# A change to a kernel

A Trainium2 kernel in raw Bass. Each change is traced through the code before it is run; then its result is given, and at the end why.

## The inputs

From the reference program:

~~~python
kernel_name = 'mk_gnn_resnorm_d1_gnn_r8_9e3543'
~~~

The reference program's inputs, by name, type and shape:

~~~text
x: float32 [384, 1024]
src: int32 [6144]
dst: int32 [6144]
edge_type_5: int32 [6144]
L0_gnn_edge_type_weights: float32 [4]
L0_gnn_wq: float32 [1024, 1024]
L0_gnn_bq: float32 [1024]
L0_gnn_wk: float32 [1024, 1024]
L0_gnn_bk: float32 [1024]
L0_gnn_wv: float32 [1024, 1024]
L0_gnn_bv: float32 [1024]
L0_gnn_wiq: float32 [1024, 1024]
L0_gnn_biq: float32 [1024]
L0_gnn_wik: float32 [1024, 1024]
L0_gnn_bik: float32 [1024]
L0_gnn_wiv: float32 [1024, 1024]
L0_gnn_biv: float32 [1024]
L0_gnn_wo: float32 [1024, 1024]
L0_gnn_bo: float32 [1024]
~~~

## The kernel

This version passes the check below. Parts that the changes do not touch are left out, as marked.

~~~python
from contextlib import ExitStack
import concourse.bass as bass
import numpy as np
from concourse import mybir
F32 = mybir.dt.float32
F32R = mybir.dt.float32r
BF16 = mybir.dt.bfloat16
FP16 = mybir.dt.float16
I32 = mybir.dt.int32
ACT = mybir.ActivationFunctionType
ALU = mybir.AluOpType
AX_X = mybir.AxisListType.X
ds = bass.ds
P = 128
N = 384
NT = N // P
F = 1024
KT = F // P
HEADS = 16
D = F // HEADS
PAIRS = HEADS // 2
HALF = 512
ETYPES = 4
LN_EPS = 1e-5
E = 6144
CHUNKS = E // P
GC = 8
GROUPS = CHUNKS // GC
GE = GC * P
WC = 4
WINDOWS = CHUNKS // WC
BEYOND = float(1 << 18)
RING = 4
L1_TILES = 3 * KT
IV_TILE = L1_TILES
PAIR_TILE = IV_TILE + KT
WO_TILE = PAIR_TILE + 2 * PAIRS
TILES = WO_TILE + KT
LAST_TILES = TILES - RING
SCORE_PLACE = 3
VALUE_PLACE = 3
LEAD = 2
POOL_TILE = PAIR_TILE + LEAD
FIRST_TILES = 2
WARM_UP = 9
START = N + FIRST_TILES * P
HALVES = (slice(0, HALF), slice(HALF, F))
V2_PIECES = [[(2 * n + h, HALVES[h]) for h in range(2)] for n in range(NT)]
OUT_PIECES = [[(6, HALVES[0]), (7, HALVES[1])], [(4, HALVES[0]), (1, HALVES[1])],
              [(3, HALVES[0]), (5, slice(HALF, F - HALF // 2)), (2, slice(F - HALF // 2, F))]]
NEG = -3.0e38
UP = float(1 << 15)
SCALE = 1.0 / 8.0
def gnn_layer(nc, start, x_rows, weights, bias_cols, bias_rows, edge_weights, edge_cols, edge_rows,
              key_rows, mask_cells, out):
    with ExitStack() as ctx:
        def sb(name, shape, dt):
            return ctx.enter_context(nc.sbuf_tensor(name, shape, dt))
        def sem(name):
            return ctx.enter_context(nc.semaphore(name))
        x_hi, x_lo = sb("x_hi", [P, KT, N], F32R), sb("x_lo", [P, KT, N], F32R)
        att_hi, att_lo = x_hi, x_lo
# ... lines 63 to 65 left out
        q_lo, k_lo = h_lo[:, V0:V0 + 2, :], h_lo[:, V0 + 2:V0 + 4, :]
        w_raw = sb("w_raw", [P, RING, F], F32)
        w_hi, w_lo = sb("w_hi", [P, RING, F], F32R), sb("w_lo", [P, RING, F], F32R)
        shared = sb("shared", [P, NT * F + 2 * NT * N], F32)
        v2_flat = shared[:, 0:NT * F]
        v2 = v2_flat.rearrange("p (n f) -> p n f", n=NT)
        vp = sb("vp", [P, 2, NT, 2, 3 * D], BF16)
        v_rest = sb("v_rest", [P, NT, P], F32)
        probs_flat = shared[:, NT * F:NT * F + 2 * NT * N]
        probs = probs_flat.rearrange("p (a n) -> p a n", n=N)
        mask = sb("mask", [P, NT, N], F32)
        ident = sb("ident", [P, P], F32)
        res = sb("res", [P, NT, F], F32)
        scratch = sb("scratch", [P, 3 * 2 * NT * N // 2], F32)
# ... lines 80 to 91 left out
        turned_hi, turned_lo = (p.rearrange("p (h b m q) -> p h b m q", h=2, b=NT, m=NT) for p in planes[1:])
        bcol = sb("bcol", [P, L1_TILES + 2 * PAIRS], F32)
        neg_max, row_sum, row_inv = (sb(n, [P, 2 * NT], F32) for n in ("neg_max", "row_sum", "row_inv"))
        downs = sb("downs", [P, NT], F32)
        stats = sb("stats", [P, NT, 18], F32)
        mean_var = sb("mean_var", [P, NT, 2], F32)
        std = sb("std", [P, NT], F32)
        rstd, shift = sb("rstd", [P, NT], F32), sb("shift", [P, NT], F32)
        h_hi_flat, h_lo_flat = (h[:, :, :].rearrange("p b n -> p (b n)") for h in (h_hi, h_lo))
        plane_lo = [probs_flat[:, 0:NT * N // 2].bitcast(FP16).rearrange("p (b n) -> p b n", b=NT),
                    sb("plane_lo_odd", [P, NT, N], FP16)]
        def w_part(t, s, cols):
            if isinstance(t, int) and t >= LAST_TILES:
                place = slice((t - LAST_TILES) * F + cols.start, (t - LAST_TILES) * F + cols.stop)
                return h_hi_flat[:, place], h_lo_flat[:, place]
            return w_hi[:, s, cols], w_lo[:, s, cols]
        def start_raw(k):
            return shared[:, START * k:START * (k + 1)]
        def x_raw(k):
            return start_raw(k)[:, 0:N]
        def first_raw(k):
            return start_raw(k)[:, N:START].rearrange("p (t c) -> p t c", t=FIRST_TILES)
        def first_part(w, k):
            return w[:, 0:FIRST_TILES, k * P:(k + 1) * P]
# ... lines 116 to 118 left out
        later = res_flat[:, 0:WC * P // 2].bitcast(BF16)
        unread = res_flat[:, GE:2 * GE].bitcast(mybir.dt.uint8).rearrange("p (s e) -> p s e", s=8)
        ew, ew_abs, ew_exp, ew_ln, ew_pos, soft = (
            sb(n, [P, ETYPES], F32) for n in ("ew", "ew_abs", "ew_exp", "ew_ln", "ew_pos", "soft"))
        bank = [ctx.enter_context(nc.psum_tensor(f"bank{i}", [P, HALF], F32)) for i in range(8)]
        acc = bank[6:8]
        layer_acc = bank[4:8]
        score_bank = bank[0:6]
        ROW_TILES = (0, 2, 4, 1, 3, 5)
        att_bank = bank[0]
        def v_pair(a):
            return v2[:, :, ds(a * P, P)].rearrange("p n (h d) -> p n h d", h=2)
        def v_part(par, z):
            return vp[:, par, :, :, z * D:(z + 1) * D]
        raw_loaded = [sem(f"raw_loaded{s}") for s in range(RING)]
        start_loaded = [sem(f"start_loaded{k}") for k in range(KT)]
        small_loaded = sem("small_loaded")
        edges_loaded = sem("edges_loaded")
        scratch_stored = sem("scratch_stored")
        table_made, table_filled = sem("table_made"), sem("table_filled")
# ... lines 139 to 153 left out
        acc_free = sem("acc_free")
        consts = sem("consts")
        consts_dve = sem("consts_dve")
        edge_prep = sem("edge_prep")
        softplus_ln = sem("softplus_ln")
        v2_acc, v2_ready = sem("v2_acc"), sem("v2_ready")
        vp_hi_done, vp_done = sem("vp_hi_done"), sem("vp_done")
        scores_seen = sem("scores_seen")
        scores_ready, masked, exp_done = (sem(n) for n in ("scores_ready", "masked", "exp_done"))
        pv_done = sem("pv_done")
        v_step = sem("v_step")
        inv_ready, plane_hi_done, plane_lo_done = (
            sem(n) for n in ("inv_ready", "plane_hi_done", "plane_lo_done"))
        turned_hi_landed, turned_lo_landed = (
            [sem(f"{n}{h}") for h in range(2)] for n in ("turned_hi_landed", "turned_lo_landed"))
        att_hi_done, att_lo_done = sem("att_hi_done"), sem("att_lo_done")
        res_ready = sem("res_ready")
# ... lines 171 to 178 left out
        def _(sp):
            def ring_tile(s):
                sp.dma_start(w_raw[:, s, :], weights[s, :, :]).then_inc(raw_loaded[s], 16)
            def load_tile(t, s):
                sp.wait_ge(w_hi_done, t - RING + 1)
                if t - RING >= POOL_TILE:
                    sp.wait_ge(w_lo_pool, t - RING + 1 - POOL_TILE)
                else:
                    sp.wait_ge(w_lo_dve, t - RING + 1)
                sp.dma_start(w_raw[:, s, :], weights[ds(t, 1), :, :].rearrange("a p n -> (a p) n"))\
                  .then_inc(raw_loaded[s], 16)
            def load_rows(g, slot):
                sp.dma_start(keyb[:, slot, :], key_rows[ds(g, 1), :].to_broadcast([P, GE]))\
                  .then_inc(rows_loaded, 16)
            def start_block(k):
                sp.dma_start(start_raw(k), start[k, :, :]).then_inc(start_loaded[k], 16)
            def third_tile(h):
                sp.dma_start(w_raw[:, FIRST_TILES, HALVES[h]], weights[FIRST_TILES, :, HALVES[h]])\
                  .then_inc((third_half_loaded, raw_loaded[FIRST_TILES])[h], 16)
# ... lines 198 to 224 left out
            def turn(a, h):
                if a:
                    sp.wait_ge(pv_done, NT * a)
                sp.wait_ge(plane_hi_done, 2 * NT * a + NT * (h + 1))
                sp.dma_start_transpose(turned_hi[:, h, :, :, :].rearrange("p b m q -> p (b m) q"),
                                       plane_hi[:, h, :, :].rearrange("p b n -> p (b n)"))\
                  .then_inc(turned_hi_landed[h], 16)
                sp.wait_ge(plane_lo_done, 2 * NT * a + NT * (h + 1))
                sp.dma_start_transpose(turned_lo[:, h, :, :, :].rearrange("p b m q -> p (b m) q"),
                                       plane_lo[h].rearrange("p b n -> p (b n)"))\
                  .then_inc(turned_lo_landed[h], 16)
# ... lines 236 to 252 left out
            for n in range(NT):
                for h, half in enumerate(HALVES):
                    if n < NT - 1:
                        sp.wait_ge(out_act, 2 * n + h + 1)
                    else:
                        sp.wait_ge((out_dve, out_act)[h], (1, 2 * n + 1)[h])
                    sp.dma_start(out[n * P:(n + 1) * P, half], res[:, n, half]).then_inc(stored, 16)
            sp.wait_ge(stored, 16 * 2 * NT)
        @block.gpsimd
        def _(pool):
            nc.gpsimd.memset(later[:, :], 1.0).then_inc(pool_step, 1)
            nc.gpsimd.memset(ident[:, :], 0.0).then_inc(pool_step, 1)
            pool.wait_ge(pool_step, 2)
            nc.gpsimd.affine_select(out=later[:, :], in_=later[:, :], compare_op=ALU.is_gt, fill=0.0, base=0,
                                    pattern=[[1, WC * P]], channel_multiplier=-1).then_inc(consts, 1)
            nc.gpsimd.affine_select(out=ident[:, :], in_=ident[:, :], compare_op=ALU.not_equal, fill=1.0, base=0,
                                    pattern=[[1, P]], channel_multiplier=-1).then_inc(consts, 1)
            def low_part(t, s):
                pool.wait_ge(w_hi_done, t + 1)
                cols = slice(0, F)
                hi, lo = w_part(t, s, cols)
                nc.gpsimd.tensor_tensor(lo, w_raw[:, s, cols], hi.bitcast(F32), ALU.subtract)\
                    .then_inc(w_lo_pool, 1)
            def low_halves(t, s):
                pool.wait_ge(w_hi_done, t + 1)
                for h, cols in enumerate(HALVES):
                    hi, lo = w_part(t, s, cols)
                    nc.gpsimd.tensor_tensor(lo, w_raw[:, s, cols], hi.bitcast(F32), ALU.subtract)\
                        .then_inc((left_lo_pool, w_lo_pool)[h], 1)
            def v_low(a, par):
                if not (isinstance(a, int) and a == 0):
                    pool.wait_ge(vp_done, a)
                pool.wait_ge(vp_hi_done, a + 1)
                for n in range(NT):
                    ins = nc.gpsimd.tensor_tensor(v_rest[:, n, :].rearrange("p (h d) -> p h d", h=2),
                                                  v_pair(a)[:, n, :, :], v_part(par, 0)[:, n, :, :], ALU.subtract)
                ins.then_inc(v_step, 1)
                rest = v_rest[:, :, :].rearrange("p n (h d) -> p (n h) d", h=2)
                middle, low = (v_part(par, z).rearrange("p n h d -> p (n h) d") for z in (1, 2))
                pool.wait_ge(v_step, 3 * a + 1)
                nc.gpsimd.sem_inc(v_step, 1)
                nc.gpsimd.tensor_copy(middle, rest).then_inc(v_step, 1)
                pool.wait_ge(v_step, 3 * a + 3)
                nc.gpsimd.tensor_tensor(low, rest, middle, ALU.subtract).then_inc(vp_done, 1)
            pool.wait_ge(table_filled, 16)
            pool.wait_ge(values_ready, 1)
            for w in range(WINDOWS):
                if w % (GC // WC) == 0:
                    pool.wait_ge(cells_ready, w // (GC // WC) + 1)
                if w:
                    pool.wait_ge(cells_stored, 16 * WC * w)
                for c in range(WC * w, WC * (w + 1)):
                    nc.gpsimd.indirect_dma_start(
                        out=mask_cells, out_offset=bass.IndirectOffsetOnAxis(ap=cell[:, c:c + 1], axis=0),
                        in_=cell_value[:, c:c + 1], in_offset=None, bounds_check=N * N - 1, oob_is_err=False)\
                        .then_inc(cells_stored, 16)
            pool.wait_ge(cells_stored, 16 * CHUNKS)
            pool.dma_start(mask[:, :, :], mask_cells.rearrange("(t p n) a -> p t (n a)", t=NT, p=P))\
                .then_inc(mask_loaded, 16)
            def step(j, par):
                t = PAIR_TILE + 2 * j
                s0 = (2 * par + LEAD) % RING
                low_part(t + LEAD, s0)
                if isinstance(j, int) and j == 0:
                    pool.wait_ge(res_loaded, 16)
                    pool.wait_ge(bo_loaded, 16)
                    for n in range(NT):
                        nc.gpsimd.tensor_tensor(res[:, n, :], res[:, n, :], bo_row, ALU.add).then_inc(res_ready, 1)
                if not (isinstance(j, int) and j < 1):
                    v_low(j - 1, 1 - par)
                    pool.wait_ge(plane_lo_done, 2 * NT * j)
                if isinstance(j, int) and j == PAIRS - 1:
                    low_halves(t + LEAD + 1, s0 + 1)
                else:
                    low_part(t + LEAD + 1, s0 + 1)
            step(0, 0)
            step(1, 1)
            with pool.Fori(1, PAIRS // 2 - 1) as jj:
                step(2 * jj, 0)
                step(2 * jj + 1, 1)
            step(PAIRS - 2, 0)
            step(PAIRS - 1, 1)
            low_part(WO_TILE + 2, 2)
            v_low(PAIRS - 1, 1)
            pool.wait_ge(plane_lo_done, 2 * NT * PAIRS)
            low_part(WO_TILE + 3, 3)
            for i in range(RING):
                low_part(LAST_TILES + i, i)
        @block.scalar
        def _(act):
            act.dma_start(x_raw(0), start[0, :, 0:N]).then_inc(start_loaded[0], 16)
            for k in (2, 4):
                act.dma_start(start_raw(k), start[k, :, :]).then_inc(start_loaded[k], 16)
            act.wait_ge(consts_dve, 1)
            nc.scalar.activation(std[:, 0:1], zeros[:, 0:1], ACT.Copy)
            def high_part(t, s, raws):
                act.wait_ge(raw_loaded[s], 16 * (raws - 1 if s < FIRST_TILES else raws))
                nc.scalar.activation(w_part(t, s, slice(0, F))[0], w_raw[:, s, :], ACT.Copy).then_inc(w_hi_done, 1)
            def split(t, s, raws):
                act.wait_ge(tile_done, t - RING + 1)
                high_part(t, s, raws)
            def start_high(k):
                act.wait_ge(start_loaded[k] if k else first_w_loaded, 16)
                nc.scalar.activation(first_part(w_hi, k), first_raw(k), ACT.Copy)\
                    .then_inc(*((first_hi, 1) if k < KT - 1 else (w_hi_done, FIRST_TILES)))
                act.wait_ge(start_loaded[k], 16)
                nc.scalar.activation(x_hi[:, k, :], x_raw(k), ACT.Copy).then_inc(x_hi_done, 1)
            def third_high(h):
                act.wait_ge((third_half_loaded, raw_loaded[FIRST_TILES])[h], 16)
                nc.scalar.activation(w_hi[:, FIRST_TILES, HALVES[h]], w_raw[:, FIRST_TILES, HALVES[h]], ACT.Copy)\
                    .then_inc((third_half_hi, w_hi_done)[h], 1)
# ... lines 364 to 370 left out
            nc.scalar.activation(ew_exp[:, :], ew_abs[:, :], ACT.Exp, scale=-1.0).then_inc(act_step, 1)
            act.wait_ge(act_step, 2)
            nc.scalar.activation(ew_ln[:, :], ew_exp[:, :], ACT.Ln, bias=1.0).then_inc(softplus_ln, 1)
            def group(g, first=False):
                for s in range(RING):
                    t = RING * g + s
                    if not (first and s == 0):
                        high_part(t + LEAD, (s + LEAD) % RING, g + 1 + (s + LEAD) // RING)
                    act.wait_ge(tile_done, t + 1)
                    nc.scalar.activation(h_hi[:, ds(t, 1), :].rearrange("p a n -> p (a n)"), layer_acc[s][:, 0:N],
                                         ACT.Identity, bias=bcol[:, ds(t, 1)]).then_inc(acc_hi, 1)
            group(0, first=True)
            with act.Fori(1, GROUPS) as g:
                group(g)
            for t in range(IV_TILE, PAIR_TILE):
                split(t + LEAD, (t + LEAD) % RING, (t + LEAD) // RING + 1)
                if t == IV_TILE + RING:
                    nc.scalar.activation(ew_abs[:, 0:1], zeros[:, 0:1], ACT.Exp)
            def evacuate(t, u, slot, which):
                act.wait_ge(tile_done, t + 1)
                nc.scalar.activation((q_hi, k_hi)[which][:, slot, :], acc[which][:, 0:N],
                                     ACT.Identity, bias=bcol[:, ds(u, 1)]).then_inc(pair_hi, 1)
            def att_high(a):
                act.wait_ge(pv_done, NT * a + NT)
                nc.scalar.activation(att_hi[:, ds(a, 1), :].rearrange("p a n -> p (a n)"), att_bank[:, 0:N],
                                     ACT.Copy, scale=1.0 / UP).then_inc(att_hi_done, 1)
            def v_high(a, par):
                nc.scalar.activation(v_part(par, 0), v_pair(a), ACT.Copy).then_inc(vp_hi_done, 1)
            def exps(a, places):
                for place in places:
                    act.wait_ge(masked, 2 * NT * a + (place + 1))
                    nc.scalar.activation(probs[:, place, :], probs[:, place, :], ACT.Exp,
                                         bias=neg_max[:, place:place + 1], scale=-1.0,
                                         accum_out=row_sum[:, place:place + 1]).then_inc(exp_done, 1)
            def high_planes(a, places):
                for place in places:
                    h, b = divmod(place, NT)
                    if b == 0:
                        if not (isinstance(a, int) and a == 0):
                            act.wait_ge(turned_hi_landed[h], 16 * a)
                        act.wait_ge(inv_ready, 2 * a + (h + 1))
                    nc.scalar.activation(plane_hi[:, h, b, :], probs[:, place, :], ACT.Copy,
                                         scale=row_inv[:, place:place + 1]).then_inc(plane_hi_done, 1)
            def softmax(a, q_tile=None, k_tile=None):
                exps(a, range(0, 4))
                if q_tile is not None:
                    evacuate(*q_tile)
                high_planes(a, (0,))
                exps(a, (4,))
                high_planes(a, (1,))
                exps(a, (5,))
                high_planes(a, range(2, 4))
                if k_tile is not None:
                    evacuate(*k_tile)
                high_planes(a, range(4, 6))
            def step(j, par, first=0):
                t = PAIR_TILE + 2 * j
                a = j - 1
                s0 = (2 * par + LEAD) % RING
                raws = (t + LEAD) // RING + 1 if isinstance(j, int) else first
                attend = not (isinstance(j, int) and j < 1)
                more = not (isinstance(j, int) and j < 2)
                split(t + LEAD, s0, raws)
                if attend:
                    if isinstance(j, int) and a == 0:
                        act.wait_ge(v2_ready, 2 * NT)
                    v_high(a, 1 - par)
                split(t + LEAD + 1, s0 + 1, raws)
                q_tile = (t, L1_TILES + 2 * j, par, 0)
                k_tile = (t + 1, L1_TILES + 1 + 2 * j, par, 1)
                if not attend:
                    evacuate(*q_tile)
                    evacuate(*k_tile)
                elif not more:
                    softmax(a, q_tile, k_tile)
                elif isinstance(j, int) and j == 2:
                    softmax(a, q_tile)
                    evacuate(*k_tile)
                    att_high(j - 2)
                else:
                    softmax(a)
                    evacuate(*q_tile)
                    att_high(j - 2)
                    evacuate(*k_tile)
# ... lines 455 to 469 left out
            for n in range(NT):
                act.wait_ge(var_ready, n + 1)
                nc.scalar.activation(std[:, n:n + 1], mean_var[:, n, 1:2], ACT.Sqrt, bias=LN_EPS)\
                    .then_inc(std_ready, 1)
                act.wait_ge(rstd_ready, n + 1)
                for half in HALVES if n < NT - 1 else HALVES[1:]:
                    nc.scalar.activation(res[:, n, half], res[:, n, half], ACT.Identity, bias=shift[:, n:n + 1],
                                         scale=rstd[:, n:n + 1]).then_inc(out_act, 1)
        @block.vector
        def _(dve):
            steps = [0, 0]
            def then_settle(ins):
                steps[1] += 1
                ins.then_inc(dve_step, 1)
                dve.wait_ge(dve_step, steps[0] + steps[1])
            def new_part(before):
                steps[0], steps[1] = before, 0
            nc.vector.memset(zeros[:, :], 0.0).then_inc(consts_dve, 1)
            nc.vector.memset(mask[:, :, :], NEG).then_inc(acc_free, 2)
            nc.vector.memset(downs[:, :], 1.0 / UP)
            def low_part(t, s):
                dve.wait_ge(w_hi_done, t + 1)
                cols = slice(0, F)
                hi, lo = w_part(t, s, cols)
                nc.vector.tensor_tensor(lo, w_raw[:, s, cols], hi.bitcast(F32), ALU.subtract)\
                    .then_inc(w_lo_dve, 1)
            def start_low(k):
                dve.wait_ge(*((first_hi, k + 1) if k < KT - 1 else (w_hi_done, FIRST_TILES)))
                nc.vector.tensor_tensor(first_part(w_lo, k), first_raw(k), first_part(w_hi, k).bitcast(F32),
                                        ALU.subtract)\
                    .then_inc(*((first_lo, 1) if k < KT - 1 else (w_lo_dve, FIRST_TILES)))
                dve.wait_ge(x_hi_done, k + 1)
                nc.vector.tensor_tensor(x_lo[:, k, :], x_raw(k), x_hi[:, k, :].bitcast(F32),
                                        ALU.subtract).then_inc(x_lo_done, 1)
            def third_low(h):
                dve.wait_ge((third_half_hi, w_hi_done)[h], (1, FIRST_TILES + 1)[h])
                nc.vector.tensor_tensor(w_lo[:, FIRST_TILES, HALVES[h]], w_raw[:, FIRST_TILES, HALVES[h]],
                                        w_hi[:, FIRST_TILES, HALVES[h]].bitcast(F32), ALU.subtract)\
                    .then_inc((third_half_lo, w_lo_dve)[h], 1)
# ... lines 509 to 540 left out
            def count_later(g, slot, chunks):
                for c in chunks:
                    n = P * (WC - c % WC)
                    nc.vector.scalar_tensor_tensor(
                        out=unread[:, c, 0:n],
                        in0=keyb[:, slot, P * c:P * c + n].rearrange("p a e -> p (a e)"),
                        scalar=key[:, ds(GC * g + c, 1)], in1=later[:, 0:n],
                        op0=ALU.is_equal, op1=ALU.mult, accum_out=n_later[:, ds(GC * g + c, 1)]).then_inc(dve_step, 1)
                    steps[1] += 1
            def choose_cells(g):
                mine = ds(GC * g, GC)
                dve.wait_ge(dve_step, steps[0] + steps[1])
                nc.vector.scalar_tensor_tensor(out=cell[:, mine], in0=n_later[:, mine], scalar=BEYOND,
                                               in1=key[:, mine], op0=ALU.mult, op1=ALU.add)\
                    .then_inc(cells_ready, 1)
            def evacuate(t, s):
                dve.wait_ge(acc_hi, t + 1)
                nc.vector.scalar_tensor_tensor(
                    out=h_lo[:, ds(t, 1), :].rearrange("p a n -> p (a n)"), in0=layer_acc[s][:, 0:N],
                    scalar=bcol[:, ds(t, 1)],
                    in1=h_hi[:, ds(t, 1), :].rearrange("p a n -> p (a n)").bitcast(F32),
                    op0=ALU.add, op1=ALU.subtract).then_inc(acc_free, 1)
            dve.wait_ge(small_loaded, 32)
            def group(g, slot):
                t = RING * g
                for s in range(RING):
                    low_part(t + LEAD + s, (LEAD + s) % RING)
                    if s == 0:
                        dve.wait_ge(rows_loaded, 16 * g + 16)
                    count_later(g, slot, range(2 * s, 2 * s + 1))
                    evacuate(t + s, s)
                    count_later(g, slot, range(2 * s + 1, 2 * s + 2))
                choose_cells(g)
# ... lines 574 to 585 left out
            STEPS_PER_GROUP = GC
# ... lines 587 to 591 left out
            def lows(t):
                low_part(t + LEAD, (t + LEAD) % RING)
# ... lines 594 to 596 left out
            for n in range(NT):
                for h in range(2):
# ... lines 599 to 602 left out
                    nc.vector.tensor_tensor(v2[:, n, h * HALF:(h + 1) * HALF], bank[2 * n + h][:, :],
                                            row[:, h * HALF:(h + 1) * HALF], ALU.add).then_inc(v2_ready, 1)
            def evacuate_pair(u, slot, which):
                dve.wait_ge(pair_hi, (u - L1_TILES) + 1)
                nc.vector.scalar_tensor_tensor(
                    out=(q_lo, k_lo)[which][:, slot, :], in0=acc[which][:, 0:N], scalar=bcol[:, ds(u, 1)],
                    in1=(q_hi, k_hi)[which][:, slot, :].bitcast(F32),
                    op0=ALU.add, op1=ALU.subtract).then_inc(acc_free, 1)
            def att_low(a):
                dve.wait_ge(att_hi_done, a + 1)
                att = ds(a, 1)
                nc.vector.scalar_tensor_tensor(
                    out=att_lo[:, att, :].rearrange("p a n -> p (a n)"), in0=att_bank[:, 0:N], scalar=1.0 / UP,
                    in1=att_hi[:, att, :].rearrange("p a n -> p (a n)").bitcast(F32),
                    op0=ALU.mult, op1=ALU.subtract).then_inc(att_lo_done, 1)
            def mask_scores(a, place):
                i = ROW_TILES[place]
                if place == 0 and not (isinstance(a, int) and a == 0):
                    dve.wait_ge(turned_lo_landed[0], 16 * a)
                if place == NT and not (isinstance(a, int) and a == 0):
                    dve.wait_ge(plane_lo_done, 2 * NT * a)
                dve.wait_ge(scores_ready, 2 * NT * a + (i + 1))
                dve.sem_inc(scores_seen, 1)
                nc.vector.tensor_tensor_reduce(out=probs[:, place, :], in0=score_bank[i][:, 0:N],
                                               in1=mask[:, i // 2, :], scale=-SCALE, scalar=3.0e38, op0=ALU.add,
                                               op1=ALU.min, accum_out=neg_max[:, place:place + 1]).then_inc(masked, 1)
            def invert(a, h):
                dve.wait_ge(exp_done, 2 * NT * a + NT * (h + 1))
                cols = slice(NT * h, NT * (h + 1))
                then_settle(nc.vector.tensor_tensor(row_inv[:, cols], row_sum[:, cols], downs[:, :], ALU.mult))
                then_settle(nc.vector.reciprocal(row_inv[:, cols], row_inv[:, cols]))
                dve.sem_inc(inv_ready, 1)
            def low_planes(a, places):
                for place in places:
                    h, b = divmod(place, NT)
                    if b and not h:
                        dve.wait_ge(plane_lo_done, 2 * NT * a + place)
                    if place == NT and not (isinstance(a, int) and a == 0):
                        dve.wait_ge(turned_lo_landed[1], 16 * a)
                    dve.wait_ge(plane_hi_done, 2 * NT * a + (place + 1))
                    nc.vector.scalar_tensor_tensor(out=plane_lo[h][:, b, :], in0=probs[:, place, :],
                                                   scalar=row_inv[:, place:place + 1], in1=plane_hi[:, h, b, :],
                                                   op0=ALU.mult, op1=ALU.subtract).then_inc(plane_lo_done, 1)
            def attention(a, q_tile=None, k_tile=None):
                if isinstance(a, int) and a == 0:
                    dve.wait_ge(mask_loaded, 16)
                    dve.wait_ge(res_ready, NT)
                for place in range(5):
                    mask_scores(a, place)
                invert(a, 0)
                mask_scores(a, 5)
                if q_tile is not None:
                    evacuate_pair(*q_tile)
                low_planes(a, (0, 1))
                invert(a, 1)
                low_planes(a, range(2, 4))
                if k_tile is not None:
                    evacuate_pair(*k_tile)
                low_planes(a, range(4, 6))
            def step(j, par):
                t = PAIR_TILE + 2 * j
                a = j - 1
                more = not (isinstance(j, int) and j < 2)
                q_tile = (L1_TILES + 2 * j, par, 0)
                k_tile = (L1_TILES + 1 + 2 * j, par, 1)
                if isinstance(j, int) and j < 1:
                    evacuate_pair(*q_tile)
                    evacuate_pair(*k_tile)
                elif not more:
                    attention(a, q_tile, k_tile)
                elif isinstance(j, int) and j == 2:
                    attention(a, q_tile)
                    evacuate_pair(*k_tile)
                    att_low(j - 2)
                else:
                    attention(a)
                    evacuate_pair(*q_tile)
                    att_low(j - 2)
                    evacuate_pair(*k_tile)
            SOFTMAX_STEPS = 4
# ... lines 683 to 712 left out
        def _(pe):
            def tile_ready(t, pair_tile=False):
                if pair_tile and not (isinstance(t, int) and t < POOL_TILE):
                    pe.wait_ge(w_lo_pool, t + 1 - POOL_TILE)
                else:
                    pe.wait_ge(w_lo_dve, t + 1)
            def by_outputs(out_ps, s, k, moving_hi, moving_lo):
                cols = slice(k * P, (k + 1) * P)
                pe.matmul(out_ps, w_hi[:, s, cols], moving_hi, start=(k == 0), stop=False)
                pe.matmul(out_ps, w_hi[:, s, cols], moving_lo, start=False, stop=False)
                return pe.matmul(out_ps, w_lo[:, s, cols], moving_hi, start=False, stop=(k == KT - 1))
            def by_nodes(pieces, t, left_hi, left_lo, start, stop):
                last = []
                for i, (left, which) in enumerate(((left_hi, 0), (left_hi, 1), (left_lo, 0))):
                    for b, cols in pieces:
                        ins = pe.matmul(bank[b][:, 0:cols.stop - cols.start], left,
                                        w_part(t, t % RING, cols)[which],
                                        start=(start and i == 0), stop=(stop and i == 2))
                        if i == 2:
                            last.append(ins)
                return last
# ... lines 734 to 738 left out
                def first_products(w, x):
                    for t in range(FIRST_TILES):
                        ins = pe.matmul(layer_acc[t][:, 0:N], w[:, t, cols], x[:, k, :],
                                        start=(k == 0 and w is w_hi and x is x_hi), stop=(k == KT - 1 and x is x_lo))
                        if k == KT - 1 and x is x_lo:
                            ins.then_inc(tile_done, 1)
# ... lines 745 to 784 left out
            def scores(a, par):
                pe.wait_ge(pair_hi, 2 * a + 2)
                pe.wait_ge(acc_free, L1_TILES + 3 + 2 * a)
                for b in range(NT):
                    q = slice(b * P, (b + 1) * P)
                    for left, right in ((q_hi, k_hi), (q_lo, k_hi), (q_hi, k_lo)):
                        if b == 0 and right is k_lo:
                            pe.wait_ge(acc_free, L1_TILES + 4 + 2 * a)
                        for h in range(2):
                            here = slice(h * D, (h + 1) * D)
                            ins = pe.matmul(score_bank[2 * b + h][:, 0:N], left[here, par, q], right[here, par, :],
                                            start=(left is q_hi and right is k_hi), stop=(right is k_lo))
                            if right is k_lo:
                                ins.then_inc(scores_ready, 1)
            def values(a, par):
                pe.wait_ge(vp_done, a + 1)
                if isinstance(a, int) and a == PAIRS - 1:
                    pe.wait_ge(att_lo_done, a)
                else:
                    pe.wait_ge(masked, 2 * NT * a + 2 * NT + 1)
                def products(turned, z, start=False, stop=False):
                    for m in range(NT):
                        for h in range(2):
                            rows = slice(h * D, (h + 1) * D)
                            ins = pe.matmul(att_bank[rows, 0:N].rearrange("p (b q) -> p b q", b=NT),
                                            vp[:, par, m, h, z * D:(z + 1) * D], turned[:, h, :, m, :],
                                            start=(start and m == 0), stop=(stop and m == NT - 1))
                        if stop:
                            ins.then_inc(pv_done, 1)
                for h in range(2):
                    pe.wait_ge(turned_hi_landed[h], 16 * a + 16)
                for z in range(3):
                    products(turned_hi, z, start=(z == 0))
                for h in range(2):
                    pe.wait_ge(turned_lo_landed[h], 16 * a + 16)
                for z in range(2):
                    products(turned_lo, z, stop=(z == 1))
            def step(j, par):
                start = isinstance(j, int) and j < 1
                more = not (isinstance(j, int) and j < 2)
                a = j - 1
                t = PAIR_TILE + 2 * j
                for which in range(2):
                    tile_ready(t + which, pair_tile=True)
                    pe.wait_ge(acc_free, L1_TILES + 2 * j + (which + 1))
                    for k in range(KT):
                        ins = by_outputs(acc[which][:, 0:N], 2 * par + which, k, h_hi[:, which * KT + k, :],
                                         h_lo[:, which * KT + k, :])
                        if k == KT - 1:
                            ins.then_inc(tile_done, 1)
                        if start:
                            continue
                        if which == 0 and k == SCORE_PLACE:
                            if not (isinstance(j, int) and j < 3):
                                pe.wait_ge(att_lo_done, j - 2)
                            if isinstance(a, int) and a == 0:
                                pe.wait_ge(v2_ready, 2 * NT)
                            scores(a, 1 - par)
                            if more and not (isinstance(j, int) and j < 4):
                                values(j - 2, par)
                        if which == 1 and k == VALUE_PLACE and isinstance(j, int) and j == 2:
                            values(0, par)
                    if which == 0 and isinstance(j, int) and j == 3:
                        values(1, par)
# ... lines 849 to 853 left out
            left, right = slice(0, 1), slice(1, 2)
            def project(n, k, pieces=slice(None)):
                if n == 0:
                    if k == 1 and pieces == left:
                        pe.wait_ge(left_lo_pool, 1)
                    else:
                        tile_ready(WO_TILE + k, pair_tile=True)
                    pe.wait_ge(att_lo_done, k + 1)
                cols = slice(n * P, (n + 1) * P)
                return by_nodes(OUT_PIECES[n][pieces], WO_TILE + k, att_hi[:, k, cols], att_lo[:, k, cols],
                                k == 0, k == KT - 1)
# ... lines 865 to 893 left out
_OUT = (N, F)
def kernel(x, src, dst, edge_type_5, L0_gnn_edge_type_weights, L0_gnn_wq, L0_gnn_bq, L0_gnn_wk, L0_gnn_bk,
# ... lines 896 to 899 left out
    def by_out(w):
        return np.asarray(w).reshape(KT, P, KT, P).transpose(0, 3, 2, 1).reshape(KT, P, F)
    def by_in(w):
        return np.asarray(w).T.reshape(KT, P, F)
# ... lines 904 to 924 left out
    args = [nc.dram_tensor(n, v.shape, mybir.dt.from_np(v.dtype), kind="ExternalInput").ap()
            for n, v in arrays.items()]
    key_rows = nc.dram_tensor("key_rows", (GROUPS, GE), F32, kind="Internal").ap()
    mask_cells = nc.dram_tensor("mask_cells", (N * N, 1), F32, kind="Internal").ap()
    out = nc.dram_tensor("out", _OUT, F32, kind="ExternalOutput").ap()
# ... lines 930 to 933 left out
~~~

## The check

Each version is built for the chip and then run in the instruction-level simulator with its race detector on. The run must end, and the outputs must be finite and agree with the reference within bounds. A version can fail by a data race, a semaphore race, a deadlock, NaN or inf, wrong values, a read of memory that it has not written, or a refusal by the build. The simulator fills memory that was never written with NaN and refuses most reads of bytes that still belong to an earlier tile. The race detector takes semaphore waits and drains, with what follows from them, as order. Queue order serves between TensorE's matmuls and transposes, except in the row-tile case below; on another engine it does not order a compute instruction's write after an earlier compute instruction's read, whatever the distance. It also counts as data races, when nothing orders them, two engines on one PSUM bank and 32-partition quadrant, reads included; two matmuls from different row tiles of one tiling mode into one bank and quadrant; and two Pool instructions in which different Q7 cores both read or both write the same 16 partitions, the cores being counted from each operand's start partition. A wait on an engine's compute instruction covers its earlier compute instructions. Most reads of SBUF or PSUM bytes last written under another tensor's name are refused, padding included.

## Change 1, to the kernel above

~~~diff
--- before.py
+++ after.py
@@ -50,6 +50,8 @@
               [(3, HALVES[0]), (5, slice(HALF, F - HALF // 2)), (2, slice(F - HALF // 2, F))]]
 NEG = -3.0e38
 UP = float(1 << 15)
+FULL = float(1 << 15)
+LEAST = 1e-25
 SCALE = 1.0 / 8.0
 def gnn_layer(nc, start, x_rows, weights, bias_cols, bias_rows, edge_weights, edge_cols, edge_rows,
               key_rows, mask_cells, out):
@@ -69,8 +71,10 @@
         shared = sb("shared", [P, NT * F + 2 * NT * N], F32)
         v2_flat = shared[:, 0:NT * F]
         v2 = v2_flat.rearrange("p (n f) -> p n f", n=NT)
-        vp = sb("vp", [P, 2, NT, 2, 3 * D], BF16)
-        v_rest = sb("v_rest", [P, NT, P], F32)
+        vp = sb("vp", [P, 2, 2, NT, P], FP16)
+        v_scale = sb("v_scale", [P, F], F32)
+        back = sb("back", [P, KT], F32)
+        ones = sb("ones", [P, P], BF16)
         probs_flat = shared[:, NT * F:NT * F + 2 * NT * N]
         probs = probs_flat.rearrange("p (a n) -> p a n", n=N)
         mask = sb("mask", [P, NT, N], F32)
@@ -98,8 +102,10 @@
         std = sb("std", [P, NT], F32)
         rstd, shift = sb("rstd", [P, NT], F32), sb("shift", [P, NT], F32)
         h_hi_flat, h_lo_flat = (h[:, :, :].rearrange("p b n -> p (b n)") for h in (h_hi, h_lo))
-        plane_lo = [probs_flat[:, 0:NT * N // 2].bitcast(FP16).rearrange("p (b n) -> p b n", b=NT),
-                    sb("plane_lo_odd", [P, NT, N], FP16)]
+        plane_lo_odd = sb("plane_lo_odd", [P, NT, N], FP16)
+        plane_lo = [probs_flat[:, 0:NT * N // 2].bitcast(FP16).rearrange("p (b n) -> p b n", b=NT), plane_lo_odd]
+        v_size = [probs_flat[:, F:F + HALF].bitcast(BF16), probs_flat[:, F + HALF:2 * F].bitcast(BF16),
+                  plane_lo_odd[:, :, :].rearrange("p b n -> p (b n)")[:, 0:F].bitcast(BF16)]
         def w_part(t, s, cols):
             if isinstance(t, int) and t >= LAST_TILES:
                 place = slice((t - LAST_TILES) * F + cols.start, (t - LAST_TILES) * F + cols.stop)
@@ -122,14 +128,15 @@
             sb(n, [P, ETYPES], F32) for n in ("ew", "ew_abs", "ew_exp", "ew_ln", "ew_pos", "soft"))
         bank = [ctx.enter_context(nc.psum_tensor(f"bank{i}", [P, HALF], F32)) for i in range(8)]
         acc = bank[6:8]
+        size_bank = bank[4:6]
         layer_acc = bank[4:8]
         score_bank = bank[0:6]
         ROW_TILES = (0, 2, 4, 1, 3, 5)
         att_bank = bank[0]
         def v_pair(a):
-            return v2[:, :, ds(a * P, P)].rearrange("p n (h d) -> p n h d", h=2)
+            return v2[:, :, ds(a * P, P)]
         def v_part(par, z):
-            return vp[:, par, :, :, z * D:(z + 1) * D]
+            return vp[:, par, z, :, :]
         raw_loaded = [sem(f"raw_loaded{s}") for s in range(RING)]
         start_loaded = [sem(f"start_loaded{k}") for k in range(KT)]
         small_loaded = sem("small_loaded")
@@ -157,11 +164,13 @@
         edge_prep = sem("edge_prep")
         softplus_ln = sem("softplus_ln")
         v2_acc, v2_ready = sem("v2_acc"), sem("v2_ready")
-        vp_hi_done, vp_done = sem("vp_hi_done"), sem("vp_done")
+        sizes_made, sums_done, sums_read = sem("sizes_made"), sem("sums_done"), sem("sums_read")
+        scales_made, back_made = sem("scales_made"), sem("back_made")
+        v_scaled, vp_hi_done, vp_hi_seen, vp_done = (
+            sem(n) for n in ("v_scaled", "vp_hi_done", "vp_hi_seen", "vp_done"))
         scores_seen = sem("scores_seen")
         scores_ready, masked, exp_done = (sem(n) for n in ("scores_ready", "masked", "exp_done"))
         pv_done = sem("pv_done")
-        v_step = sem("v_step")
         inv_ready, plane_hi_done, plane_lo_done = (
             sem(n) for n in ("inv_ready", "plane_hi_done", "plane_lo_done"))
         turned_hi_landed, turned_lo_landed = (
@@ -279,21 +288,15 @@
                     hi, lo = w_part(t, s, cols)
                     nc.gpsimd.tensor_tensor(lo, w_raw[:, s, cols], hi.bitcast(F32), ALU.subtract)\
                         .then_inc((left_lo_pool, w_lo_pool)[h], 1)
+            def scale_values(a):
+                for n in range(NT):
+                    mine = v2[:, n, ds(a * P, P)]
+                    ins = nc.gpsimd.tensor_tensor(mine, mine, v_scale[:, ds(a * P, P)], ALU.mult)
+                ins.then_inc(v_scaled, 1)
             def v_low(a, par):
-                if not (isinstance(a, int) and a == 0):
-                    pool.wait_ge(vp_done, a)
                 pool.wait_ge(vp_hi_done, a + 1)
-                for n in range(NT):
-                    ins = nc.gpsimd.tensor_tensor(v_rest[:, n, :].rearrange("p (h d) -> p h d", h=2),
-                                                  v_pair(a)[:, n, :, :], v_part(par, 0)[:, n, :, :], ALU.subtract)
-                ins.then_inc(v_step, 1)
-                rest = v_rest[:, :, :].rearrange("p n (h d) -> p (n h) d", h=2)
-                middle, low = (v_part(par, z).rearrange("p n h d -> p (n h) d") for z in (1, 2))
-                pool.wait_ge(v_step, 3 * a + 1)
-                nc.gpsimd.sem_inc(v_step, 1)
-                nc.gpsimd.tensor_copy(middle, rest).then_inc(v_step, 1)
-                pool.wait_ge(v_step, 3 * a + 3)
-                nc.gpsimd.tensor_tensor(low, rest, middle, ALU.subtract).then_inc(vp_done, 1)
+                nc.gpsimd.sem_inc(vp_hi_seen, 1)
+                nc.gpsimd.tensor_tensor(v_part(par, 1), v_pair(a), v_part(par, 0), ALU.subtract).then_inc(vp_done, 1)
             pool.wait_ge(table_filled, 16)
             pool.wait_ge(values_ready, 1)
             for w in range(WINDOWS):
@@ -318,8 +321,14 @@
                     pool.wait_ge(bo_loaded, 16)
                     for n in range(NT):
                         nc.gpsimd.tensor_tensor(res[:, n, :], res[:, n, :], bo_row, ALU.add).then_inc(res_ready, 1)
+                if isinstance(j, int) and j == 1:
+                    pool.wait_ge(scales_made, 1)
+                    scale_values(0)
+                    scale_values(1)
+                elif not (isinstance(j, int) and j < 1):
+                    v_low(j - 1, 1 - par)
+                    scale_values(j)
                 if not (isinstance(j, int) and j < 1):
-                    v_low(j - 1, 1 - par)
                     pool.wait_ge(plane_lo_done, 2 * NT * j)
                 if isinstance(j, int) and j == PAIRS - 1:
                     low_halves(t + LEAD + 1, s0 + 1)
@@ -327,6 +336,7 @@
                     low_part(t + LEAD + 1, s0 + 1)
             step(0, 0)
             step(1, 1)
+            v_low(0, 0)
             with pool.Fori(1, PAIRS // 2 - 1) as jj:
                 step(2 * jj, 0)
                 step(2 * jj + 1, 1)
@@ -393,8 +403,12 @@
             def att_high(a):
                 act.wait_ge(pv_done, NT * a + NT)
                 nc.scalar.activation(att_hi[:, ds(a, 1), :].rearrange("p a n -> p (a n)"), att_bank[:, 0:N],
-                                     ACT.Copy, scale=1.0 / UP).then_inc(att_hi_done, 1)
+                                     ACT.Copy, scale=back[:, ds(a, 1)]).then_inc(att_hi_done, 1)
+            def size(n):
+                act.wait_ge(v2_ready, 2 * n + 2)
+                nc.scalar.activation(v_size[n], v2[:, n, :], ACT.Abs).then_inc(sizes_made, 1)
             def v_high(a, par):
+                act.wait_ge(v_scaled, a + 1)
                 nc.scalar.activation(v_part(par, 0), v_pair(a), ACT.Copy).then_inc(vp_hi_done, 1)
             def exps(a, places):
                 for place in places:
@@ -430,10 +444,16 @@
                 raws = (t + LEAD) // RING + 1 if isinstance(j, int) else first
                 attend = not (isinstance(j, int) and j < 1)
                 more = not (isinstance(j, int) and j < 2)
+                if not attend:
+                    size(0)
+                if isinstance(j, int) and j == 2:
+                    act.wait_ge(back_made, 1)
+                    v_high(0, 0)
                 split(t + LEAD, s0, raws)
-                if attend:
-                    if isinstance(j, int) and a == 0:
-                        act.wait_ge(v2_ready, 2 * NT)
+                if not attend:
+                    for n in range(1, NT):
+                        size(n)
+                if more:
                     v_high(a, 1 - par)
                 split(t + LEAD + 1, s0 + 1, raws)
                 q_tile = (t, L1_TILES + 2 * j, par, 0)
@@ -487,6 +507,7 @@
             nc.vector.memset(zeros[:, :], 0.0).then_inc(consts_dve, 1)
             nc.vector.memset(mask[:, :, :], NEG).then_inc(acc_free, 2)
             nc.vector.memset(downs[:, :], 1.0 / UP)
+            nc.vector.memset(ones[:, :], 1.0)
             def low_part(t, s):
                 dve.wait_ge(w_hi_done, t + 1)
                 cols = slice(0, F)
@@ -608,11 +629,28 @@
                     out=(q_lo, k_lo)[which][:, slot, :], in0=acc[which][:, 0:N], scalar=bcol[:, ds(u, 1)],
                     in1=(q_hi, k_hi)[which][:, slot, :].bitcast(F32),
                     op0=ALU.add, op1=ALU.subtract).then_inc(acc_free, 1)
+            def value_sums():
+                dve.wait_ge(sums_done, 1)
+                for k in range(KT):
+                    col = k * P % HALF
+                    ins = nc.vector.scalar_tensor_tensor(
+                        out=v_scale[:, k * P:(k + 1) * P], in0=size_bank[k * P // HALF][:, col:col + P],
+                        scalar=LEAST, in1=ident[:, :], op0=ALU.max, op1=ALU.mult, accum_out=back[:, k:k + 1])
+                then_settle(ins)
+                nc.vector.tensor_scalar(back[:, :], back[:, :], 1.0 / (FULL * UP), None, ALU.mult)\
+                    .then_inc(back_made, 1)
+                for h, half in enumerate(HALVES):
+                    ins = nc.vector.tensor_scalar(v_scale[:, half], size_bank[h][:, :], LEAST, 1.0 / FULL, ALU.max,
+                                                  ALU.mult)
+                ins.then_inc(sums_read, 1)
+            def value_scales():
+                dve.wait_ge(sums_read, 1)
+                nc.vector.reciprocal(v_scale[:, :], v_scale[:, :]).then_inc(scales_made, 1)
             def att_low(a):
                 dve.wait_ge(att_hi_done, a + 1)
                 att = ds(a, 1)
                 nc.vector.scalar_tensor_tensor(
-                    out=att_lo[:, att, :].rearrange("p a n -> p (a n)"), in0=att_bank[:, 0:N], scalar=1.0 / UP,
+                    out=att_lo[:, att, :].rearrange("p a n -> p (a n)"), in0=att_bank[:, 0:N], scalar=back[:, att],
                     in1=att_hi[:, att, :].rearrange("p a n -> p (a n)").bitcast(F32),
                     op0=ALU.mult, op1=ALU.subtract).then_inc(att_lo_done, 1)
             def mask_scores(a, place):
@@ -667,7 +705,9 @@
                 k_tile = (L1_TILES + 1 + 2 * j, par, 1)
                 if isinstance(j, int) and j < 1:
                     evacuate_pair(*q_tile)
+                    value_sums()
                     evacuate_pair(*k_tile)
+                    value_scales()
                 elif not more:
                     attention(a, q_tile, k_tile)
                 elif isinstance(j, int) and j == 2:
@@ -807,18 +847,23 @@
                         for h in range(2):
                             rows = slice(h * D, (h + 1) * D)
                             ins = pe.matmul(att_bank[rows, 0:N].rearrange("p (b q) -> p b q", b=NT),
-                                            vp[:, par, m, h, z * D:(z + 1) * D], turned[:, h, :, m, :],
+                                            vp[:, par, z, m, rows], turned[:, h, :, m, :],
                                             start=(start and m == 0), stop=(stop and m == NT - 1))
                         if stop:
                             ins.then_inc(pv_done, 1)
                 for h in range(2):
                     pe.wait_ge(turned_hi_landed[h], 16 * a + 16)
-                for z in range(3):
+                for z in range(2):
                     products(turned_hi, z, start=(z == 0))
                 for h in range(2):
                     pe.wait_ge(turned_lo_landed[h], 16 * a + 16)
-                for z in range(2):
-                    products(turned_lo, z, stop=(z == 1))
+                products(turned_lo, 0, stop=True)
+            def sum_sizes():
+                pe.wait_ge(sizes_made, NT)
+                for n in range(NT):
+                    for b, half in zip(size_bank, HALVES):
+                        ins = pe.matmul(b[:, :], ones[:, :], v_size[n][:, half], start=(n == 0), stop=(n == NT - 1))
+                ins.then_inc(sums_done, 1)
             def step(j, par):
                 start = isinstance(j, int) and j < 1
                 more = not (isinstance(j, int) and j < 2)
@@ -833,12 +878,15 @@
                         if k == KT - 1:
                             ins.then_inc(tile_done, 1)
                         if start:
+                            if which == 1 and k == 0:
+                                sum_sizes()
                             continue
                         if which == 0 and k == SCORE_PLACE:
                             if not (isinstance(j, int) and j < 3):
                                 pe.wait_ge(att_lo_done, j - 2)
                             if isinstance(a, int) and a == 0:
                                 pe.wait_ge(v2_ready, 2 * NT)
+                                pe.wait_ge(sums_read, 1)
                             scores(a, 1 - par)
                             if more and not (isinstance(j, int) and j < 4):
                                 values(j - 2, par)
~~~

### Trace

1. Hunks in order.
- Constants `FULL` = 2^15 and `LEAST` = 1e-25.
- `vp` becomes FP16 [P,2,2,NT,P]; `v_rest` goes; `v_scale` [P,F], `back` [P,KT] and `ones` [P,P] arrive.
- `plane_lo_odd` is named; `v_size[0..2]` alias `shared` (through `probs_flat`) and `plane_lo_odd`.
- `size_bank` = banks 4 and 5; `v_pair` and `v_part` lose the head split.
- Semaphores: `v_step` goes; `sizes_made`, `sums_done`, `sums_read`, `scales_made`, `back_made`, `v_scaled` and `vp_hi_seen` arrive.
- Pool: `scale_values`, a shorter `v_low`, step 1 reordered, `v_low(0, 0)` after step 1.
- ACT: `size`, `v_high` waits on `v_scaled`, `att_high` scales by `back`, `v_high(0, 0)` moves to step 2.
- DVE: `ones` memset, `value_sums`, `value_scales`, `att_low` scales by `back`.
- PE: `values` has 2+1 products instead of 3+2; `sum_sizes` in step 0; a `sums_read` wait before `scores(0)`.

2. Space per partition. `vp` goes from 4608 to 3072 bytes and `v_rest` frees 1536. `v_scale` adds 4096, `back` 32, `ones` 256. The net is +1312 bytes. Lines 63 to 65 hold other allocations and are left out, so the total cannot be formed. It stays a small residual risk.

3. Do the `v_size` views fit? `probs_flat` has 2304 floats. `[F:F+HALF]` is 1024..1536 and the next is 1536..2048; each is 512 floats, or 1024 BF16. `plane_lo_odd` has 1152 halves, of which 1024 are taken. All three match `v2[:, n, :]`, 1024 wide.

4. Who used those bytes before? `shared` held `start_raw(k)`, 640 floats each, and later `keyb`; `v_size[0]` and `[1]` lie at 4096..5120 of `shared`, inside blocks 6 and 7. Readers of `start_raw(k)` were ACT `start_high` and DVE `start_low`. ACT's own earlier reads need more than queue order. DVE waited `x_hi_done` up to 8, later incremented `v2_ready`, and `size(n)` waits `v2_ready >= 2n+2`. That orders both engines' reads before the writes. The name written is `shared` in both cases.

5. Who overwrites them next? DVE `mask_scores(0, 2)` writes floats 768..1152 of `probs`. DVE waited `sums_done` in step 0, and that sits on the last `sum_sizes` matmul, so PE's reads are over. `low_planes` into `plane_lo_odd` follows on the same engine.

6. Banks 4 and 5. Their last users before step 0 are the v2 pieces for n = 2, read by DVE at `v2_ready` 5 and 6. `sum_sizes` waits `sizes_made >= 3`, and the third `size` waited `v2_ready >= 6`. The running accumulation at that moment is in `acc[1]`, bank 7, so no `start` clears another group's bits. Each bank gets three matmuls, n = 0 starting and n = 2 stopping. DVE reads after `sums_done`; PE writes banks 4 and 5 again in `scores(0)` after `pe.wait_ge(sums_read, 1)`, carried by the last DVE read. ACT reads only `acc` then. No collision.

7. `ones` is memset on DVE with no increment. PE reaches it through `sizes_made`, ACT, `v2_ready`, a later DVE instruction; that wait covers the memset. Operands are BF16 by BF16 into fp32, 512 columns: legal.

8. `ident` is now read by DVE. Pool writes it with `consts` second. The wait on `consts` is in lines left out, so the order cannot be shown directly. `ident` existed for an earlier use, whose results presumably flow into the edge work before step 0. A small risk remains.

9. `value_sums` on DVE. Eight instructions write `v_scale` slices and `back[:, k]`; the last goes through `then_settle`, which covers the earlier ones. The in-place scaling of `back` and the rewriting of `v_scale` follow that wait. `value_scales` waits `sums_read` before the in-place `reciprocal`; that same wait covers the `back` write, so `att_low`'s scalar read later on DVE is ordered. ACT has `back_made`. Each instruction has at most one PSUM input.

10. Does the additional `dve_step` upset counts? `steps[1]` is raised with it, but the later calls of `new_part` are in lines 683 to 712, left out. Were `before` a literal there, later settles would pass one early. `SOFTMAX_STEPS = 4` still matches `attention`, two settles in each of two `invert` calls. Step 0 used none before; the base cannot be checked.

11. Pool order. Step 1: `low_part`, wait `scales_made`, `scale_values(0)` and `(1)` (`v_scaled` 1, 2), wait `plane_lo_done >= 6`, `low_part`, then `v_low(0, 0)` waiting `vp_hi_done >= 1`. ACT step 2 gives it: `v_high(0, 0)` needs `v_scaled >= 1`. Step 2: `v_low(1, 1)`, then `scale_values(2)`. Step 5: `v_low(4)`, `scale_values(5)`. Step 7: `v_low(6)`, `scale_values(7)`, `v_scaled` = 8, which the tail's `v_high(7)` needs. The in-place v2 write follows ACT's `size` reads by `sizes_made`, `sums_done`, `scales_made`.

12. Deadlock in step 0? ACT: `size(0)`, `split`, `size(1)`, `size(2)`, `split`, then `evacuate`. None needs a PE result from step 0 before `evacuate`; `split(t+2)` needs `tile_done` t-1. PE finishes the q tile and one slice, then waits `sizes_made`. DVE evacuates q, waits `sums_done`, then evacuates k. No cycle. The second tile's `acc_free` need is 26 = 2 + 24, not dependent on q.

13. Deadlock in step 2? ACT waits `back_made` (DVE step 0) and `v_scaled` 1 (Pool step 1). PE `values(0)` waits `vp_done` 1, from `v_low(0, 0)`. Step 3's `values(1)` waits `vp_done` 2 from Pool step 2. Step 4's `values(2)` needs 3, given in Pool step 3. SP's reload of tile PAIR+8 needs Pool's step 1 first `low_part`. All close.

14. `vp` slot reuse without the old `vp_done` wait. `v_high(2, 0)` in ACT step 3 overwrites pair 0. ACT step 2 ended with `att_high(0)`, waiting `pv_done >= 3`, on the last products. Pool's `v_low(2)` follows `vp_hi_done` 3 and inherits that. Pair a always follows `att_high(a-2)`. `v_rest`, which the removed waits also protected, is gone. Pool's read of the `v2` it scaled is ordered by `v_scaled` to ACT to `vp_hi_done`.

15. Values. `ones` sums |v| over 384 nodes onto every partition; the diagonal gives partition p of `back[:, k]` the sum of feature 128k+p, which is head h's row in `att_bank`. `v_scale` = FULL/sum, so |scaled v| stays at about 32768 plus BF16 rounding, under FP16's range. hi plus lo carries about 22 bits; the dropped lo-by-lo term is about 2^-22. Planes carry UP, and `back` divides by FULL*UP. `start` falls on z = 0, m = 0; `stop` on the last three m, so `pv_done` still rises by NT.

16. Operand forms. `scale=` as a [P,1] AP with `ACT.Copy` appears in `high_planes`; a pointer scalar taken at `ds` appears in DVE `evacuate`. GpSimd touches only SBUF; the Trainium skill's ban on PSUM there is kept. `vp` [128,64] slices give output rows 0..63 and 64..127 as before.

17. Weighing: no printed line yields a fault. The riskiest new access is `sum_sizes` in banks 4 and 5, closed by `sizes_made` before and `sums_read` after. Remaining doubt lies in the unseen `consts` wait, the `new_part` base and the space total. The forecast is a pass.

Verdict before the run: it passes the check (chance of passing: 80 in 100).

### Result

The version passed the check.

## Why change 1 passed

A near version read memory that it had not written, or went out of bounds:

~~~text
RuntimeError: Attempt to read data for sbuf tensor vp (id: 14) accessed memory that's uninitialized
~~~

From that version to this one:

~~~diff
--- before.py
+++ after.py
@@ -327,6 +327,4 @@
                     scale_values(1)
                 elif not (isinstance(j, int) and j < 1):
-                    if isinstance(j, int) and j == 2:
-                        v_low(0, 0)
                     v_low(j - 1, 1 - par)
                     scale_values(j)
@@ -339,4 +337,5 @@
             step(0, 0)
             step(1, 1)
+            v_low(0, 0)
             with pool.Fori(1, PAIRS // 2 - 1) as jj:
                 step(2 * jj, 0)
@@ -448,11 +447,11 @@
                 if not attend:
                     size(0)
+                if isinstance(j, int) and j == 2:
+                    act.wait_ge(back_made, 1)
+                    v_high(0, 0)
                 split(t + LEAD, s0, raws)
                 if not attend:
                     for n in range(1, NT):
                         size(n)
-                if isinstance(j, int) and j == 2:
-                    act.wait_ge(back_made, 1)
-                    v_high(0, 0)
                 if more:
                     v_high(a, 1 - par)
~~~

The place most easily broken is who writes the low half of pair 0, `vp[:, 0, 1]`, before PE's `values(0, par)`.

Here Pool issues `v_low(0, 0)` in plain Python between `step(1, 1)` and `with pool.Fori(1, PAIRS // 2 - 1) as jj`. It waits for `vp_hi_done >= 1`, which ACT's `v_high(0, 0)` gives, and makes the first `vp_done` increment. `values(0, par)` waits for `vp_done >= 1` and then reads both halves.

The near version put the call under `if isinstance(j, int) and j == 2`. `PAIRS` is 8, so Pool's steps 2 to 5 are emitted from the loop with `j` built from `jj`; the test is false there, and no Python-integer call passes 2. The call was never emitted. `v_low(1, 1)` then supplied the first `vp_done`, PE's wait was met, and `products(turned_hi, 1)` read a half nobody had written. The message names `vp` and uninitialized memory, not the instruction, so this reader is likely rather than shown.

The near version also issued ACT's `v_high(0, 0)` after the first `split`. The high half was written either way, so that move does not explain the message. The deciding rule is the code's own: `isinstance(j, int)` holds only for unrolled steps.

On a chip. No chip run of this version is shown, and a pass in the simulator leaves that open.

The trace in hindsight. The forecast was right. The deciding steps are 11 and 13: Pool's `v_low(0, 0)` stands after step 1, and `values(0)` takes `vp_done` 1 from it. Neither says why the call must stand outside the loop, where `j` is not a Python integer; step 17 named `sum_sizes` instead. Step 15 blurs one point: the `stop` argument of `products` is true for all three m and makes the `NT` increments of `pv_done`, but the matmul's own `stop` flag is set only at `m == NT - 1`. Steps 2, 8 and 10 left the space total, the `consts` wait and the `new_part` base to left-out lines, and step 8 guessed at `ident`'s earlier use; the pass settles these for the build and the simulator. Step 14's "always" for pair 7 also rests on ACT's left-out tail.

To carry over. When a one-off call is moved into a step function that is both unrolled and emitted from a register loop, check on that engine which step numbers are Python integers. If the call vanishes, check whether a later increment can meet the consumer's counted wait.
